# Window attention followed by a GRU-routed mixture-of-experts feed-forward block

A Trainium2 kernel in raw Bass, and a series of changes to it. Each change is traced through the code, then its result is given.

The printed part runs a GRU over 512 steps, in 32 tiles of 16 steps, and each step is split into two halves that use PSUM banks 0 and 1. The tensor engine multiplies fp16 high and low parts of the state and weights. The vector engine transposes and sums the gates and forms the new state, and the scalar engine applies sigmoid and tanh and stores each state in `history`. Once per tile the tensor engine transposes the stored states into banks 4 and 5, the scalar engine copies them into `routes` (the first four rows twice, as rows 8 to 11), and the vector engine takes dot products of those rows between its gate operations. Counting semaphores order the engines, and a set-up block raises several of them in advance so that the first step can start.

## The inputs

The reference program's inputs, by name, type and shape:

~~~text
L0_attn_x: float32 [8, 512, 128]
L0_attn_qkv_w: float32 [384, 128]
L0_attn_qkv_b: float32 [384]
L0_attn_rpb: float32 [16, 25]
L0_attn_proj_w: float32 [128, 128]
L0_attn_proj_b: float32 [128]
L0_ffn_gru_w_ih: float32 [3072, 128]
L0_ffn_gru_w_hh: float32 [3072, 1024]
L0_ffn_expr_w: float32 [1024, 128]
L0_ffn_ctx_w: float32 [1024, 128]
L0_ffn_ctx_b: float32 [1024]
L0_ffn_gate_w: float32 [8, 256, 128]
L0_ffn_up_w: float32 [8, 256, 128]
L0_ffn_down_w: float32 [8, 128, 256]
L0_ffn_shared_gate_w: float32 [256, 128]
L0_ffn_shared_up_w: float32 [256, 128]
L0_ffn_shared_down_w: float32 [128, 256]
~~~

## The kernel

This version passes the check below. Parts that the changes do not touch are left out, as marked.

~~~python
from contextlib import ExitStack
import concourse.bass as bass
from concourse import mybir
F32 = mybir.dt.float32
F16 = mybir.dt.float16
U32 = mybir.dt.uint32
ALU = mybir.AluOpType
ACT = mybir.ActivationFunctionType
AX_X = mybir.AxisListType.X
RMAX = bass.bass_isa.ReduceOp.max
RADD = bass.bass_isa.ReduceOp.add
P = 128
BANK = 512
def sandwich(nc, x, qkv_w, qkv_b, rpb, proj_w, proj_b, w_ih, w_hh, expr_w, ctx_w, ctx_b,
             gate_w, up_w, down_w, sgate_w, sup_w, sdown_w, out):
    B, L, C = x.shape
    HEADS = rpb.shape[0]
    K = (rpb.shape[1] + 1) // 2
    NS = K // 2
    HD = C // HEADS
    QSCALE = float(HD) ** -0.5
    TOK = B * L
    TPS = L // P
    G = w_hh.shape[1]
    GM = G // P
    CH = GM
    NEXP = gate_w.shape[0]
    FF = gate_w.shape[1]
    FC = FF // P
    NE = NEXP + 1
    SP_T = P // B
    NT = TOK // P
    HALF = CH // 2
    WIN = K * HEADS
    EPS = 1e-5
    assert C == P and B * 4 == 32 and G == NEXP * P and GM == 8
    x2_dram = nc.dram_tensor("x2_scratch", (B, L, C), F32, kind="Internal").ap()
    hs_dram = nc.dram_tensor("hs_scratch", (L, P, CH * B), F32, kind="Internal").ap()
    ctx = ExitStack()
    with ctx:
        def sb(name, shape, dt=F32):
            return ctx.enter_context(nc.sbuf_tensor(name, shape, dt))
        def sem(name):
            return ctx.enter_context(nc.semaphore(name))
        psum = ctx.enter_context(nc.psum_tensor("psum", [P, 8, BANK], F32))
# ... lines 46 to 126 left out
            def _(pool):
                nc.gpsimd.memset(ident[:, :], 0.0).then_inc(zeroed, 1)
                nc.gpsimd.memset(spread[:, :, :], 0.0).then_inc(zeroed, 1)
                nc.gpsimd.memset(head_of[:, :], 1.0).then_inc(zeroed, 1)
                nc.gpsimd.memset(eps[:, :], EPS)
                pool.wait_ge(zeroed, 3)
                nc.gpsimd.affine_select(out=ident[:, :], in_=ident[:, :], compare_op=ALU.not_equal, fill=1.0,
                                        base=0, pattern=[[-1, P]], channel_multiplier=1).then_inc(consts, 1)
                sv = spread[:, :, :].rearrange("p j (h d) -> p j h d", h=HEADS)
                nc.gpsimd.affine_select(out=sv, in_=sv, compare_op=ALU.not_equal, fill=1.0, base=0,
                                        pattern=[[-HEADS, P // HEADS], [-1, HEADS], [0, HD]],
                                        channel_multiplier=1).then_inc(consts, 1)
                nc.gpsimd.affine_select(out=head_of[:, :], in_=head_of[:, :], compare_op=ALU.is_ge, fill=0.0,
                                        base=0, pattern=[[-HD, HEADS]], channel_multiplier=1).then_inc(consts, 1)
                pool.wait_ge(consts, 3)
                nc.gpsimd.affine_select(out=head_of[:, :], in_=head_of[:, :], compare_op=ALU.is_ge, fill=0.0,
                                        base=HD - 1, pattern=[[HD, HEADS]], channel_multiplier=-1).then_inc(consts, 1)
            @block.tensor
            def _(pe):
                pe.wait_ge(consts, 1)
                landed = [0, 0]
                for n, (q, parts, _) in enumerate(small):
                    landed[q] += 16 * len(parts)
                    pe.wait_ge(raw_in[q], landed[q])
                    if n >= 2:
                        pe.wait_ge(raw_out, n - 1)
                    for m in range(sum(k for _, k in parts)):
                        last = nc.tensor.transpose(psum[:, 2 * q + m // 4, (m % 4) * P:(m % 4 + 1) * P],
                                                   raw[q][:, m * P:(m + 1) * P], ident[:, :])
                    last.then_inc(raw_tr, 1)
            @block.scalar
            def _(act):
                for n, (q, parts, dst) in enumerate(small):
                    act.wait_ge(raw_tr, n + 1)
                    for h in range(sum(k for _, k in parts) // 4):
                        last = nc.scalar.copy(dst[:, h * BANK:(h + 1) * BANK], psum[:, 2 * q + h, :])
                    last.then_inc(raw_out, 1)
                act.wait_ge(in_ready, 16 * (3 + B))
                nc.scalar.mul(qkv_bias[:, 0:1], qkv_bias[:, 0:1], QSCALE)
# ... lines 166 to 225 left out
        T_BANK, PROJ_BANK, PT_BANK = 3, 6, 7
# ... lines 227 to 253 left out
            def _(sp):
                for g in range(3):
                    sp.dma_start(raw[1][:, g * G:(g + 1) * G].rearrange("p (m k) -> p m k", k=C),
                                 ih_rows[:, g * GM:(g + 1) * GM, :]).then_inc(max_in[1], 16)
                load_hh(sp, 0, 0).then_inc(max_in[0], 16)
                def store(b):
                    sp.wait_ge(x2_done, b + 1)
                    sp.dma_start(x2_dram[bass.ds(b, 1)].rearrange("b (t p) c -> p (b t) c", p=P), x2).then_inc(x2_stored, 16)
                with sp.Fori(0, B - 1) as b:
                    store(b)
                    sp.wait_ge(max_read, b + 1)
                    load_hh(sp, 0, b + 1).then_inc(max_in[0], 16)
                sp.wait_ge(max_read, GM)
                load_hh(sp, 0, 0).then_inc(rec_in[0], 16)
                store(B - 1)
# ... lines 269 to 368 left out
            def _(pool):
                with pool.Fori(0, B) as b:
                    pool.wait_ge(qkv_done, 3 * b + 2)
                    for j in pooled:
                        for q_of, k_of in window_ops(j):
                            last = nc.gpsimd.tensor_tensor(q_of(att_prod[:, j, :]), q_of(qT), k_of(kT), ALU.mult)
                        last.then_inc(qk_pool, 1)
                pool.wait_ge(top_row, 1)
                nc.gpsimd.partition_all_reduce(w_all[:, :], w_top[:, :], P, RMAX).then_inc(top_all, 1)
# ... lines 378 to 506 left out
            def _(sp):
                with sp.Fori(0, GM // 2 - 1) as i:
                    sp.wait_ge(rec_tr, 6 * i + 3)
                    load_hh(sp, 1, i + HALF).then_inc(rec_in[1], 16)
                    sp.wait_ge(rec_tr, 6 * i + 6)
                    load_hh(sp, 0, i + 1).then_inc(rec_in[0], 16)
                sp.wait_ge(rec_tr, 3 * GM - 3)
                load_hh(sp, 1, GM - 1).then_inc(rec_in[1], 16)
# ... lines 515 to 523 left out
            def _(pe):
                for g in range(3):
                    for m in range(GM):
                        last = nc.tensor.transpose(by_group(g, m), raw[1][:, (g * GM + m) * P:(g * GM + m + 1) * P], ident[:, :])
                    last.then_inc(rec_tr, 1)
                with pe.Fori(0, GM // 2) as i:
                    for q in range(2):
                        pe.wait_ge(rec_in[q], 16 * i + 16)
                        for g in range(3):
                            pe.wait_ge(rec_lo, 6 * i + 3 * q + g + 1)
                            for c in range(CH):
                                last = nc.tensor.transpose(banks(g)[:, c, :], raw[q][:, g * G + c * P:g * G + (c + 1) * P], ident[:, :])
                            last.then_inc(rec_tr, 1)
            @block.scalar
            def _(act):
                for g in range(3):
                    act.wait_ge(rec_tr, g + 1)
                    for h in range(2):
                        last = nc.scalar.activation(w_ih_s[:, 0, :, ih_place(g, h), :], halves(g, h), ACT.Copy, scale=scale_f[:, 0:1])
                    last.then_inc(rec_hi, 1)
                with act.Fori(0, GM // 2) as i:
                    for q in range(2):
                        for g in range(3):
                            act.wait_ge(rec_tr, 6 * i + 3 * q + g + 4)
                            nc.scalar.activation(w_hh_s[:, 0, q, :, g, bass.ds(i * 32, 32)],
                                                 in_groups(g), ACT.Copy, scale=scale_f[:, 0:1]).then_inc(rec_hi, 1)
            @block.vector
            def _(dve):
                for g in range(3):
                    dve.wait_ge(rec_hi, g + 1)
                    for h in range(2):
                        last = nc.vector.scalar_tensor_tensor(w_ih_s[:, 1, :, ih_place(g, h), :], halves(g, h), scale_f[:, 0:1],
                                                              w_ih_s[:, 0, :, ih_place(g, h), :], ALU.mult, ALU.subtract)
                    last.then_inc(rec_lo, 1)
                with dve.Fori(0, GM // 2) as i:
                    for q in range(2):
                        for g in range(3):
                            dve.wait_ge(rec_hi, 6 * i + 3 * q + g + 4)
                            hi, lo = (w_hh_s[:, s, q, :, g, bass.ds(i * 32, 32)] for s in range(2))
                            nc.vector.scalar_tensor_tensor(lo, in_groups(g), scale_f[:, 0:1], hi,
                                                           ALU.mult, ALU.subtract).then_inc(rec_lo, 1)
        HB = HALF * B
        NSHIFT = NEXP // 2 + 1
        WRAP = NEXP + NSHIFT - 1
        h_parts = sb("h_parts", [P, 2, CH, 4 * B], F16)
        x_now = sb("x_now", [P, 4 * B], F16)
        state = sb("state", [P, 2, CH * B, 3])
        turned = sb("turned", [P, 2, 2, P])
        gates = sb("gates", [P, 2, 2, HB])
        xn_turned = sb("xn_turned", [P, 2 * P])
        n_terms = sb("n_terms", [P, 2, CH * B, 3])
        neg_unscale = sb("neg_unscale", [P, 1])
        r_by = sb("r_by", [P, 2, HB, 3])
        pre_n = sb("pre_n", [P, 2, HB, 3])
        w_by = sb("w_by", [P, 2, HB, 3])
        x_mean = sb("x_mean", [P, B])
        history = sb("history", [P, CH, 2, SP_T, B], F16)
        ident_16 = sb("ident_16", [P, P], F16)
        x_tile = sb("x_tile", [P, P])
        routes = sb("routes", [P, 2, WRAP, P])
        products = sb("products", [P, NSHIFT + 2, P])
        gram_now = sb("gram_now", [P, NEXP, NSHIFT + 2])
        gram = sb("gram", [P, NT + 2, NEXP, NSHIFT + 2])
        xn_ps = sem("xn_ps")
        xn_read = sem("xn_read")
        xn_ready = sem("xn_ready")
        mean_done = sem("mean_done")
        h0_ps = sem("h0_ps")
        h0_top = sem("h0_top")
        h0_all = sem("h0_all")
        h_scaled = sem("h_scaled")
        x_first = sem("x_first")
        cleared = sem("cleared")
        x_staged = sem("x_staged")
        x_used = sem("x_used")
        def two(name):
            return [sem(name + "A"), sem(name + "B")]
        h_ready, bank_free, gates_ps = two("h_ready"), two("bank_free"), two("gates_ps")
        r_turned, z_turned, r_in, z_in = two("r_turned"), two("z_turned"), two("r_in"), two("z_in")
        r_done, w_done, pre_done, n_done = two("r_done"), two("w_done"), two("pre_done"), two("n_done")
        new_state, negated, hi_done = two("new_state"), two("negated"), two("hi_done")
        kept = sem("kept")
        tile_ps = sem("tile_ps")
        tile_read = sem("tile_read")
        wrap_read = sem("wrap_read")
        tile_staged = sem("tile_staged")
        expr_ps = sem("expr_ps")
        expr_read = sem("expr_read")
        dots_done = sem("dots_done")
        gram_kept = sem("gram_kept")
        def part(parts, i):
            return parts.rearrange("p c (b f) -> p c b f", f=4)[:, :, :, i]
        def by_chunk(a):
            return a.rearrange("p (c b) -> p c b", b=B)
        def state_products(pe):
            for c in range(CH):
                for s in range(2):
                    last = nc.tensor.matmul(psum[:, 4 + c // 4, (c % 4) * P:(c % 4 + 1) * P],
                                            history[:, c, s, :, :].rearrange("p t b -> p (t b)"), ident_16[:, :],
                                            start=(s == 0), stop=(s == 1))
            return last
        def expr_products(e):
            return nc.tensor.matmul(psum[:, 6 + e // 4, (e % 4) * P:(e % 4 + 1) * P], x_tile[:, :],
                                    exprT[:, e * P:(e + 1) * P], start=True, stop=True)
        def state_copy(lo, bank):
            return nc.scalar.activation(routes[:, 0, lo:lo + 4, :].rearrange("p e d -> p (e d)"), psum[:, bank, :],
                                        ACT.Copy, scale=h_unscale_f[:, 0:1])
        def expr_copies():
            for h in range(2):
                last = nc.scalar.copy(routes[:, 1, 4 * h:4 * h + 4, :].rearrange("p e d -> p (e d)"), psum[:, 6 + h, :])
            return last
        def dot(e, k):
            a, b_ = ((routes[:, 0, e, :], routes[:, 0, e + k, :]) if k < NSHIFT
                     else (routes[:, k - NSHIFT, e, :], routes[:, 1, e, :]))
            return nc.vector.tensor_tensor_reduce(products[:, k, :], a, b_, 1.0, 0.0, ALU.mult, ALU.add, gram_now[:, e, k:k + 1])
        def keep_dots(slot):
            return nc.vector.tensor_copy(gram[:, bass.ds(slot, 1), :, :].rearrange("p a e s -> p (a e) s"), gram_now[:, :, :])
        def tokens(i):
            return xn2T[:, i * TOK // 4:(i + 1) * TOK // 4].rearrange("p (t b) -> p t b", b=B)
        def token_part(i, k):
            return x_parts[:, i * L // 4:(i + 1) * L // 4, k * B:(k + 1) * B]
        with nc.Block() as block:
            @block.gpsimd
            def _(pool):
                nc.gpsimd.memset(h_parts[:, :, :, :], 0.0).then_inc(cleared, 1)
                nc.gpsimd.memset(x_parts[:, L + 1, :], 0.0)
                nc.gpsimd.memset(x_parts[:, L, :], 0.0)
                nc.gpsimd.memset(history[:, :, :, :, :], 0.0)
                nc.gpsimd.memset(x_tile[:, :], 0.0)
                nc.gpsimd.memset(routes[:, :, :, :], 0.0)
                nc.gpsimd.memset(gram_now[:, :, :], 0.0)
                for slot, value in ((0, 0.0), (1, 1.0), (2, 0.0)):
                    nc.gpsimd.memset(r_by[:, :, :, slot], value)
                nc.gpsimd.memset(w_by[:, :, :, 0], 0.0)
                nc.gpsimd.memset(w_by[:, :, :, 2], 0.0)
                nc.gpsimd.memset(w_by[:, :, :, 1], 1.0).then_inc(cleared, 1)
                nc.gpsimd.tensor_copy(ident_16[:, :], ident[:, :])
                pool.wait_ge(h0_top, 1)
                nc.gpsimd.partition_all_reduce(h_all[:, :], w_top[:, :], P, RMAX).then_inc(h0_all, 1)
            @block.scalar
            def _(act):
                act.wait_ge(h_scaled, 1)
                for i in range(4):
                    nc.scalar.activation(token_part(i, 0), tokens(i), ACT.Copy, scale=h_scale_f[:, 0:1]).then_inc(x_first, 1)
            @block.vector
            def _(dve):
                nc.vector.tensor_reduce(x_mean[:, :], xn2T[:, :].rearrange("p (t b) -> p b t", b=B), axis=AX_X, op=ALU.add)
                dve.drain()
                nc.vector.tensor_scalar(x_mean[:, :], x_mean[:, :], 1.0 / L, None, ALU.mult).then_inc(mean_done, 1)
                dve.wait_ge(h0_ps, 1)
                dve.wait_ge(cleared, 2)
                first_h = state[:, 0, :, 2]
                full = by_chunk(first_h)
                nc.vector.tensor_tensor(full, by_chunk(psum[:, 0, 0:CH * B]),
                                        ctx_bias[:, :].unsqueeze(2).to_broadcast([P, CH, B]), ALU.add)
                dve.drain()
                nc.vector.tensor_reduce(w_top[:, :], first_h, axis=AX_X, op=ALU.max,
                                        apply_absolute_value=True).then_inc(h0_top, 1)
                dve.wait_ge(h0_all, 1)
                nc.vector.tensor_scalar(h_all[:, :], h_all[:, :], 1.0, None, ALU.max)
                dve.drain()
                nc.vector.tensor_scalar(h_exp[:, :], h_all[:, :].bitcast(U32), 0x7F800000, None, ALU.bitwise_and)
                dve.drain()
                nc.vector.tensor_scalar(h_scale[:, :], h_exp[:, :], -1.0, float(266 << 23), ALU.mult, ALU.add)
                nc.vector.tensor_scalar(h_unscale[:, :], h_exp[:, :], float(12 << 23), None, ALU.subtract)
                dve.drain().then_inc(h_scaled, 1)
                nc.vector.tensor_tensor(unscale[:, :], w_unscale[:, :].bitcast(F32), h_unscale_f, ALU.mult)
                nc.vector.tensor_scalar(first_h, first_h, h_scale_f[:, 0:1], None, ALU.mult)
                for half in range(2):
                    nc.vector.tensor_scalar(w_by[:, half, :, 1], w_by[:, half, :, 1], h_scale_f[:, 0:1], None, ALU.mult)
                dve.drain()
                nc.vector.tensor_scalar(neg_unscale[:, :], unscale[:, :], -1.0, None, ALU.mult)
                nc.vector.tensor_scalar(state[:, 0, :, 1], first_h, -1.0, None, ALU.mult)
                nc.vector.tensor_copy(part(h_parts[:, 0, :, :], 0), full)
                dve.drain()
                nc.vector.tensor_tensor(part(h_parts[:, 0, :, :], 1), full, part(h_parts[:, 0, :, :], 0), ALU.subtract)
                for i in range(4):
                    dve.wait_ge(x_first, i + 1)
                    nc.vector.scalar_tensor_tensor(token_part(i, 1), tokens(i), h_scale_f[:, 0:1], token_part(i, 0),
                                                   ALU.mult, ALU.subtract)
                dve.drain()
                for half in range(2):
                    dve.sem_inc(h_ready[half], 1)
                    dve.sem_inc(bank_free[half], 1)
                    dve.sem_inc(negated[half], 1)
                dve.sem_inc(kept, 2)
                dve.sem_inc(wrap_read, 1)
            @block.tensor
            def _(pe):
                pe.wait_ge(mean_done, 1)
                for c in range(CH):
                    last = nc.tensor.matmul(psum[:, 0, c * B:(c + 1) * B], ctxT[:, c * P:(c + 1) * P], x_mean[:, :], start=True, stop=True)
                last.then_inc(h0_ps, 1)
                pe.wait_ge(cleared, 2)
                for e in range(NEXP):
                    last = expr_products(e)
                last.then_inc(expr_ps, 1)
        with nc.Block() as block:
            PAIRS = SP_T // 2
            XN_BANK = 2
            EARLY = 2
            EXPR_FROM = 4
            def over_tiles(eng, step):
                with eng.Fori(0, NT) as n:
                    for k in range(SP_T):
                        step(n, k)
            def staged(t, tokens_of):
                return nc.gpsimd.tensor_copy(x_now[:, :].rearrange("p (b q s) -> p q s b", q=2, s=2),
                                             tokens_of.rearrange("p t (s b) -> p t s b", s=2)).then_inc(x_staged, 1)
            @block.gpsimd
            def _(pool):
                staged(0, x_parts[:, 0:2, :])
                def step(n, k):
                    if k == 0:
                        pool.wait_ge(expr_ps, n + 1)
                        nc.gpsimd.tensor_copy(x_tile[:, :], xn2T[:, bass.ds(n * P, P)]).then_inc(tile_staged, 1)
                    if k % 2 == 0:
                        pool.wait_ge(x_used, n * PAIRS + k // 2 + 1)
                        staged(2, x_parts[:, bass.ds(n * SP_T + k + 2, 2), :])
                over_tiles(pool, step)
            @block.tensor
            def _(pe):
                def state_share(q, half, chunks):
                    for c in chunks:
                        for s in range(2):
                            for j in range(4):
                                last = nc.tensor.matmul(psum[32 * j:32 * j + 32, half, 0:3 * P], h_parts[:, q, c, :],
                                                        w_hh_s[:, s, half, 4 * c + j, :, :].rearrange("p g r -> p (g r)"),
                                                        start=False, stop=(c == CH - 1 and s == 1), skip_group_check=True)
                    return last
                def token_products(columns, place):
                    for s in range(2):
                        for j in range(4):
                            last = nc.tensor.matmul(psum[32 * j:32 * j + 32, columns, 0:2 * P], x_now[:, :],
                                                    w_ih_s[:, s, j, place:place + 2, :].rearrange("p g r -> p (g r)"),
                                                    start=(s == 0), stop=False, skip_group_check=True)
                    return last
                def token_share(half):
                    return token_products(half, 2 + 2 * half)
                def token_n():
                    token_products(XN_BANK, 0).then_inc(xn_ps, 1)
                pe.wait_ge(x_staged, 1)
                token_n()
                def step(n, k):
                    q = k % 2
                    t1 = n * SP_T + k + 1
                    if q == 0:
                        pe.wait_ge(bank_free[0], t1)
                        token_share(0)
                    else:
                        pe.wait_ge(x_staged, n * PAIRS + k // 2 + 2)
                        pe.wait_ge(xn_read, n * PAIRS + k // 2 + 1)
                        token_n()
                    pe.wait_ge(h_ready[0], t1)
                    state_share(q, 0, range(0, HALF))
                    pe.wait_ge(bank_free[1], t1)
                    if q == 0:
                        token_share(1).then_inc(x_used, 1)
                    state_share(q, 1, range(0, EARLY))
                    pe.wait_ge(h_ready[1], t1)
                    state_share(q, 0, range(HALF, CH)).then_inc(gates_ps[0], 1)
                    state_share(q, 1, range(EARLY, CH)).then_inc(gates_ps[1], 1)
                    if k == 0:
                        pe.wait_ge(kept, n * SP_T + 2)
                        pe.wait_ge(wrap_read, n + 1)
                        state_products(pe).then_inc(tile_ps, 1)
                    if EXPR_FROM <= k < EXPR_FROM + NEXP:
                        e = k - EXPR_FROM
                        if e == 0:
                            pe.wait_ge(tile_staged, n + 1)
                            pe.wait_ge(expr_read, n + 1)
                        last = expr_products(e)
                        if e == NEXP - 1:
                            last.then_inc(expr_ps, 1)
                over_tiles(pe, step)
            @block.vector
            def _(dve):
                def summed(q, half, g):
                    by_part = turned[:, half, g, :].rearrange("p (k f) -> p k f", f=4)
                    return nc.vector.tensor_tensor(gates[:, half, g, :], by_part[:, :, 2 * q], by_part[:, :, 2 * q + 1], ALU.add)
                def row(triples):
                    return triples.rearrange("p k three -> p (k three)")
                def turn_xn(pairs):
                    dve.wait_ge(xn_ps, pairs)
                    nc.vector.transpose(xn_turned[:, :], psum[:, XN_BANK, 0:2 * P]).then_inc(xn_read, 1)
                def sum_xn(pairs):
                    dve.wait_ge(xn_read, pairs)
                    by_part = xn_turned[:, :].rearrange("p (k q s) -> p q k s", q=2, s=2)
                    nc.vector.tensor_tensor(n_terms[:, :, :, 2], by_part[:, :, :, 0], by_part[:, :, :, 1],
                                            ALU.add).then_inc(xn_ready, 1)
                def to_gates(t1, q, half):
                    bank = psum[:, half, 0:3 * P].rearrange("p (g r) -> p g r", g=3)
                    here = slice(half * HB, (half + 1) * HB)
                    dve.wait_ge(gates_ps[half], t1)
                    nc.vector.transpose(turned[:, half, 0, :], bank[:, 0, :]).then_inc(r_turned[half], 1)
                    nc.vector.transpose(turned[:, half, 1, :], bank[:, 1, :]).then_inc(z_turned[half], 1)
                    dve.wait_ge(r_turned[half], t1)
                    summed(q, half, 0).then_inc(r_in[half], 1)
                    nc.vector.transpose(n_terms[:, :, here, 0:2].rearrange("p q k s -> p k q s"), bank[:, 2, :]).then_inc(bank_free[half], 1)
                    dve.wait_ge(z_turned[half], t1)
                    summed(q, half, 1).then_inc(z_in[half], 1)
                def to_candidate(t1, q, half):
                    here = slice(half * HB, (half + 1) * HB)
                    dve.wait_ge(r_done[half], t1)
                    dve.wait_ge(bank_free[half], t1 + 1)
                    nc.vector.tensor_tensor_scan(row(pre_n[:, half, :, :]), row(r_by[:, half, :, :]), row(n_terms[:, q, here, :]),
                                                 0.0, ALU.mult, ALU.add).then_inc(pre_done[half], 1)
                def to_state(t1, q, half):
                    here = slice(half * HB, (half + 1) * HB)
                    parts = h_parts[:, 1 - q, half * HALF:(half + 1) * HALF, :]
                    full = by_chunk(state[:, 1 - q, here, 2])
                    dve.wait_ge(n_done[half], t1)
                    dve.wait_ge(w_done[half], t1)
                    dve.wait_ge(negated[half], t1)
                    nc.vector.tensor_tensor_scan(row(state[:, 1 - q, here, :]), row(w_by[:, half, :, :]), row(state[:, q, here, :]),
                                                 0.0, ALU.mult, ALU.add).then_inc(new_state[half], 1)
                    dve.wait_ge(new_state[half], t1)
                    nc.vector.tensor_copy(part(parts, 2 * (1 - q)), full).then_inc(hi_done[half], 1)
                    dve.wait_ge(hi_done[half], t1)
                    nc.vector.tensor_tensor(part(parts, 2 * (1 - q) + 1), full, part(parts, 2 * (1 - q)), ALU.subtract).then_inc(h_ready[half], 1)
                def step(n, k):
                    q = k % 2
                    t1 = n * SP_T + k + 1
                    e = (k // 2 - 1) % NEXP
                    to_gates(t1, q, 0)
                    to_candidate(t1, q, 0)
                    if k == 2:
                        dve.wait_ge(tile_read, n + 1)
                    if k == 3:
                        dve.wait_ge(expr_read, n + 1)
                    if k == 6:
                        dve.wait_ge(wrap_read, n + 2)
                    dot(e, 1 if q == 0 else NSHIFT)
                    dve.wait_ge(kept, t1)
                    to_state(t1, q, 0)
                    to_gates(t1, q, 1)
                    to_candidate(t1, q, 1)
                    dot(e, 2 if q == 0 else NSHIFT + 1)
                    to_state(t1, q, 1)
                    if q == 0:
                        dot(e, 3)
                        dot(e, 4)
                    else:
                        turn_xn(n * PAIRS + k // 2 + 2)
                        last = dot(e, 0)
                        if k == 1:
                            last.then_inc(dots_done, 1)
                        sum_xn(n * PAIRS + k // 2 + 2)
                        if k == 1:
                            dve.wait_ge(dots_done, n + 1)
                            keep_dots(n).then_inc(gram_kept, 1)
                            dve.wait_ge(gram_kept, n + 1)
                        dve.wait_ge(xn_ready, n * PAIRS + k // 2 + 2)
                turn_xn(1)
                sum_xn(1)
                dve.wait_ge(xn_ready, 1)
                over_tiles(dve, step)
            @block.scalar
            def _(act):
                by_unscale = nc.scalar.alloc_register("by_unscale")
                by_neg_unscale = nc.scalar.alloc_register("by_neg_unscale")
                nc.scalar.reg_load(by_unscale, unscale[0:1, 0:1].bitcast(U32))
                nc.scalar.reg_load(by_neg_unscale, neg_unscale[0:1, 0:1].bitcast(U32))
                nc.scalar.preload_act_table(ACT.Sigmoid)
                def step(n, k):
                    q = k % 2
                    t1 = n * SP_T + k + 1
                    for half in range(2):
                        here = slice(half * HB, (half + 1) * HB)
                        act.wait_ge(r_in[half], t1)
                        nc.scalar.activation(r_by[:, half, :, 2], gates[:, half, 0, :], ACT.Sigmoid,
                                             scale=by_unscale).then_inc(r_done[half], 1)
                        act.wait_ge(z_in[half], t1)
                        nc.scalar.activation(w_by[:, half, :, 2], gates[:, half, 1, :], ACT.Sigmoid,
                                             scale=by_neg_unscale).then_inc(w_done[half], 1)
                        act.wait_ge(pre_done[half], t1)
                        nc.scalar.activation(state[:, q, here, 0], pre_n[:, half, :, 2], ACT.Tanh,
                                             scale=by_unscale).then_inc(n_done[half], 1)
                        act.wait_ge(new_state[half], t1)
                        nc.scalar.mul(state[:, 1 - q, here, 1], state[:, 1 - q, here, 2], -1.0).then_inc(negated[half], 1)
                    act.wait_ge(h_ready[1], t1 + 1)
                    if k == 0:
                        act.wait_ge(tile_ps, n + 1)
                    now = h_parts[:, 1 - q, :, :].rearrange("p c (b f) -> p c f b", f=4)[:, :, 2 * (1 - q):2 * (2 - q), :]
                    nc.scalar.copy(history[:, :, :, k, :], now).then_inc(kept, 1)
                    if k == 1:
                        act.wait_ge(dots_done, n + 1)
                        state_copy(0, 4)
                        state_copy(4, 5).then_inc(tile_read, 1)
                    if k == 2:
                        act.wait_ge(expr_ps, n + 1)
                        expr_copies().then_inc(expr_read, 1)
                    if k == 3:
                        state_copy(NEXP, 4).then_inc(wrap_read, 1)
                over_tiles(act, step)
        taken[0] = 0
        expT = carve(NE, 6, P)
        mix = carve(NT, NEXP)
        ew_in = [sem("ew_in0"), sem("ew_in1")]
        ew_tr = sem("ew_tr")
        ew_out = sem("ew_out")
        last_ps = sem("last_ps")
        last_read = sem("last_read")
        last_dots = sem("last_dots")
        last_kept = sem("last_kept")
        loads = []
        for kind, (w, sw) in enumerate(((gate_w, sgate_w), (up_w, sup_w), (down_w, sdown_w))):
            for lo in range(0, NEXP, 4):
                loads.append((kind, lo, 4, w[lo:lo + 4]))
            loads.append((kind, NEXP, 1, sw.unsqueeze(0)))
        with nc.Block() as block:
            @block.sync
            def _(sp):
                for n, (kind, lo, ne, w) in enumerate(loads):
                    if n >= 2:
                        sp.wait_ge(ew_tr, n - 1)
                    if kind < 2:
                        sp.dma_start(raw[n % 2][:, 0:2 * ne * P].rearrange("p (e k) -> p e k", k=P), w.rearrange("e (f p) k -> p (e f) k", p=P)).then_inc(ew_in[n % 2], 16)
                    else:
                        sp.dma_start(raw[n % 2][:, 0:2 * ne * P].rearrange("p (e k) -> p e k", k=FF), w.rearrange("e p k -> p e k")).then_inc(ew_in[n % 2], 16)
            @block.tensor
            def _(pe):
                state_products(pe).then_inc(last_ps, 1)
                for n, (kind, lo, ne, w) in enumerate(loads):
                    pe.wait_ge(ew_in[n % 2], 16 * (n // 2 + 1))
                    if n >= 2:
                        pe.wait_ge(ew_out, n - 1)
                    for m in range(2 * ne):
                        last = nc.tensor.transpose(psum[:, 2 * (n % 2) + m // 4, (m % 4) * P:(m % 4 + 1) * P],
                                                   raw[n % 2][:, m * P:(m + 1) * P], ident[:, :])
                    last.then_inc(ew_tr, 1)
            @block.scalar
            def _(act):
                act.wait_ge(last_ps, 1)
                act.wait_ge(last_dots, 1)
                state_copy(0, 4)
                state_copy(4, 5)
                state_copy(NEXP, 4)
                act.wait_ge(expr_ps, NT + 1)
                expr_copies().then_inc(last_read, 1)
                for n, (kind, lo, ne, w) in enumerate(loads):
                    act.wait_ge(ew_tr, n + 1)
                    for h in range((ne + 1) // 2):
                        k = min(2, ne - 2 * h)
                        last = nc.scalar.copy(expT[:, lo + 2 * h:lo + 2 * h + k, 2 * kind:2 * kind + 2, :],
                                              psum[:, 2 * (n % 2) + h, 0:2 * k * P].rearrange("p (e f r) -> p e f r", e=k, f=2))
                    last.then_inc(ew_out, 1)
            @block.vector
            def _(dve):
                for k in range(NSHIFT + 2):
                    last = dot(NEXP - 1, k)
                last.then_inc(last_dots, 1)
                dve.wait_ge(last_dots, 1)
                keep_dots(NT).then_inc(last_kept, 1)
                dve.wait_ge(last_kept, 1)
                dve.wait_ge(last_read, 1)
                for e in range(NEXP):
                    for k in range(NSHIFT + 2):
                        dot(e, k)
                    dve.drain()
                keep_dots(NT + 1)
                dve.drain()
        dots = gram[:, 2:NT + 2, :, :]
        wrap = NEXP // 2
        def wide(name, n=NEXP):
            return carve(NT, n)
        length = wide("length")
        inv12 = wide("inv12", NEXP + wrap)
        e_len = wide("e_len")
        gsq = carve(NT, NEXP + wrap)
        row_sq = wide("row_sq")
        tmp = wide("tmp")
        tmp2 = wide("tmp2")
        score = wide("score")
        best = wide("best")
        best_at = carve(NT, NEXP).bitcast(U32)
        best_f = wide("best_f")
        places = carve(NEXP)
        pen = carve(4)
        pair = carve(NT, 4)
        roots_done = sem("roots_done")
        row_summed = sem("row_summed")
        row_root = sem("row_root")
        penalty_part = sem("penalty_part")
        penalty_sum = sem("penalty_sum")
        places_set = sem("places_set")
# ... lines 1010 to 1097 left out
        QT = BANK // P
        RING = 3
        UNITS = NE * FC
# ... lines 1101 to 1121 left out
        with nc.Block() as block:
            @block.sync
            def _(sp):
                sp.sem_inc(y_done, 1)
                sp.sem_inc(y_stored, 16 * QT)
                with sp.Fori(0, NT // QT) as i:
                    sp.wait_ge(y_done, i + 1)
                    for t in range(QT):
                        sp.dma_start(x2_in[:, t, :], token_rows(x2_dram, i * QT + t)).then_inc(x2t_in, 16)
                    sp.wait_ge(y_done, i + 2)
                    for t in range(QT):
                        sp.dma_start(token_rows(out, i * QT + t), y_out[:, t, :]).then_inc(y_stored, 16)
                sp.wait_ge(y_stored, 16 * NT + 16 * QT)
            @block.tensor
            def _(pe):
                pe.sem_inc(hid_done, RING)
                pe.sem_inc(down_read, 2)
                with pe.Fori(0, NT // QT) as i:
                    toks = xn2T[:, bass.ds(i * BANK, BANK)]
                    def down(e):
                        pe.wait_ge(hid_done, UNITS * i + FC * (e + 1) + RING)
                        pe.wait_ge(down_read, NE * i + e + (2 if e == 0 else 1))
                        for t in range(QT):
                            for f in range(FC):
                                last = nc.tensor.matmul(psum[:, 6 + e % 2, t * P:(t + 1) * P],
                                                        hid[(FC * e + f) % (2 * FC)][:, t * P:(t + 1) * P],
                                                        expT[:, e, 4 + f, :], start=(f == 0), stop=(f == FC - 1))
                        last.then_inc(down_ps, 1)
                    for e in range(NE):
                        for f in range(FC):
                            u = FC * e + f
                            pe.wait_ge(hid_done, UNITS * i + u + 1)
                            for k in range(2):
                                last = nc.tensor.matmul(psum[:, 2 * (u % RING) + k, :], expT[:, e, FC * k + f, :], toks,
                                                        start=True, stop=True)
                            last.then_inc(gate_ps, 1)
                        if e >= 1:
                            down(e - 1)
                    down(NE - 1)
            @block.scalar
            def _(act):
                def roots(n):
                    act.wait_ge(f_var, n)
                    nc.scalar.activation(std[:, 0, :], mv[:, 0, :, 1], ACT.Sqrt, bias=eps[:, 0:1]).then_inc(f_std, 1)
                def chunk(i, follows):
                    for u in range(UNITS):
                        act.wait_ge(gate_ps, UNITS * i + u + 1)
                        act.wait_ge(hid_done, UNITS * i + u + 1)
                        nc.scalar.activation(hid_a[u % RING], psum[:, 2 * (u % RING), :], ACT.Silu).then_inc(silu_done, 1)
                        if follows and u == FC:
                            roots(i)
                        if not follows and u == 2 * FC - 1:
                            score_roots(act)
                length_roots()
                over_chunks(act, chunk)
                roots(NT // QT)
            @block.gpsimd
            def _(pool):
                score_sums(pool)
# ... lines 1181 to 1234 left out
_INS = ['L0_attn_x', 'L0_attn_qkv_w', 'L0_attn_qkv_b', 'L0_attn_rpb', 'L0_attn_proj_w', 'L0_attn_proj_b',
        'L0_ffn_gru_w_ih', 'L0_ffn_gru_w_hh', 'L0_ffn_expr_w', 'L0_ffn_ctx_w', 'L0_ffn_ctx_b', 'L0_ffn_gate_w',
        'L0_ffn_up_w', 'L0_ffn_down_w', 'L0_ffn_shared_gate_w', 'L0_ffn_shared_up_w', 'L0_ffn_shared_down_w']
_OUTS = [((8, 512, 128), 'float32')]
def kernel(**inputs):
# ... lines 1240 to 1245 left out
    for name in _INS:
        a = _np.ascontiguousarray(inputs[name])
        arrays[f"in_{name}_dram"] = a
        args.append(nc.dram_tensor(f"in_{name}_dram", a.shape, _mybir.dt.from_np(a.dtype), kind="ExternalInput").ap())
    for i, (shape, dtype) in enumerate(_OUTS):
        dt = _mybir.dt.from_np(_np.dtype(dtype))
        args.append(nc.dram_tensor(f"out_{i}_dram", shape, dt, kind="ExternalOutput").ap())
# ... lines 1253 to 1257 left out
~~~

## The check

Each version is built for the chip and then run in the instruction-level simulator with its race detector on. The run must end, and the outputs must be finite and agree with the reference within bounds. A version can fail by a data race (a PSUM bank conflict among them), a semaphore race, a deadlock, NaN or inf, wrong values, a read of memory that it has not written, or a refusal by the build. The simulator fills memory that was never written with NaN and refuses most reads of bytes that still belong to an earlier tile.

## Change 1, to the kernel above

~~~diff
--- before.py
+++ after.py
@@ -707,7 +707,6 @@
                     dve.sem_inc(bank_free[half], 1)
                     dve.sem_inc(negated[half], 1)
                 dve.sem_inc(kept, 2)
-                dve.sem_inc(wrap_read, 1)
             @block.tensor
             def _(pe):
                 pe.wait_ge(mean_done, 1)
~~~

The change removes the vector engine's `dve.sem_inc(wrap_read, 1)` from the set-up block and leaves both waits on `wrap_read` as they were. Two things are to be checked: whether the tensor engine's `wait_ge(wrap_read, n + 1)` at `k == 0` can be met in every tile from the increments that remain, and whether the vector engine's `wait_ge(wrap_read, n + 2)` at `k == 6` can be met likewise.

The scalar engine raises `wrap_read` once per tile, by `state_copy(NEXP, 4).then_inc(wrap_read, 1)` at `k == 3`. Without the set-up line these are the only increments, so the count is 0 when tile 0 starts. There `pe.wait_ge(wrap_read, n + 1)` asks for 1, which only tile 0's own copy can give.

That copy lies behind the scalar engine's step 0, where `act.wait_ge(tile_ps, n + 1)` asks for 1. `tile_ps` is raised by `state_products(pe).then_inc(tile_ps, 1)`, the line directly behind the tensor engine's blocked wait. The tensor engine needs the scalar engine's step 3, and the scalar engine cannot leave step 0 without the tensor engine. The vector engine finishes step 0 and stops in step 1 at `dve.wait_ge(gates_ps[half], t1)`, which needs 2 where `gates_ps[0]` holds 1.

The vector wait at `k == 6` is short as well: tile 0 asks for 2 and its single copy gives 1. It is never reached, because all three engines stop in steps 0 and 1.

Verdict: it deadlocks.

Result: the version deadlocked.

~~~text
DeadlockException: Deadlock detected!
simulate(): machine quiescent with 51 timeline(s) still parked — deadlock:
  core 0 I-2507: parked on DeviceAcquire { device: Engine { engine: PE, component: WAIT_STAGE }, role: OTHER, parts: DeviceParts { mask: 65535, mode: 0 } }
  core 0 I-2507: parked on SemWait { wait: SyncWait { sync_type: semaphore, id: 189, ant_name: Some("wrap_read"), wait_mode: sem_ge_reg, wait_value: None, wait_reg: Some("PE_tmp_2504") }, receive_overhead_ns: 29 }
  core 0 I-2508: parked on DeviceAcquire { device: Engine { engine: PE, component: WAIT_STAGE }, role: OTHER, parts: DeviceParts { mask: 65535, mode: 0 } }
  core 0 I-2509: parked on DeviceAcquire { device: Engine { engine: PE, component: WAIT_STAGE }, role: OTHER, parts: DeviceParts { mask: 65535, mode: 0 } }
[cut]
~~~

## Change 2, to the kernel above

~~~diff
--- before.py
+++ after.py
@@ -707,7 +707,6 @@
                     dve.sem_inc(bank_free[half], 1)
                     dve.sem_inc(negated[half], 1)
                 dve.sem_inc(kept, 2)
-                dve.sem_inc(wrap_read, 1)
             @block.tensor
             def _(pe):
                 pe.wait_ge(mean_done, 1)
@@ -785,7 +784,7 @@
                     state_share(q, 1, range(EARLY, CH)).then_inc(gates_ps[1], 1)
                     if k == 0:
                         pe.wait_ge(kept, n * SP_T + 2)
-                        pe.wait_ge(wrap_read, n + 1)
+                        pe.wait_ge(wrap_read, n)
                         state_products(pe).then_inc(tile_ps, 1)
                     if EXPR_FROM <= k < EXPR_FROM + NEXP:
                         e = k - EXPR_FROM
@@ -852,7 +851,7 @@
                     if k == 3:
                         dve.wait_ge(expr_read, n + 1)
                     if k == 6:
-                        dve.wait_ge(wrap_read, n + 2)
+                        dve.wait_ge(wrap_read, n + 1)
                     dot(e, 1 if q == 0 else NSHIFT)
                     dve.wait_ge(kept, t1)
                     to_state(t1, q, 0)
~~~

The change removes the set-up increment of `wrap_read` and lowers by one the count in the tensor engine's wait at `k == 0` and the vector engine's wait at `k == 6`. Two things are to be checked: whether each wait on `wrap_read` still stands for the same `state_copy(NEXP, 4)` as before, and whether the first tile's `state_products` may run with no increment of `wrap_read` behind it.

`wrap_read` is now raised only by `state_copy(NEXP, 4).then_inc(wrap_read, 1)`, once per tile at `k == 3`. Before tile n the count is n, so `pe.wait_ge(wrap_read, n)` asks for the copies of tiles 0 to n - 1. At `k == 6` the vector engine asks for n + 1, the copies of tiles 0 to n. The count and both thresholds fell by one together, so each wait names the same copy. To finish its step 3 the scalar engine needs nothing that the vector engine raises after step 3, so the wait at `k == 6` is met.

In tile 0 the tensor engine's wait asks for 0 and passes. The removed increment stood for no copy: no earlier tile exists whose read of bank 4 has to finish. It also carried no other order, because `dve.sem_inc(kept, 2)` is the line before it on the same engine, and `pe.wait_ge(kept, n * SP_T + 2)` asks for exactly those 2 in tile 0. `state_products` therefore still starts after that point of the set-up.

Verdict: it passes the check.

Result: the version passed the check.

## Change 3, to the kernel above

~~~diff
--- before.py
+++ after.py
@@ -811,11 +811,14 @@
                     by_part = xn_turned[:, :].rearrange("p (k q s) -> p q k s", q=2, s=2)
                     nc.vector.tensor_tensor(n_terms[:, :, :, 2], by_part[:, :, :, 0], by_part[:, :, :, 1],
                                             ALU.add).then_inc(xn_ready, 1)
+                def turn_r(t1, half):
+                    dve.wait_ge(gates_ps[half], t1)
+                    nc.vector.transpose(turned[:, half, 0, :], psum[:, half, 0:P]).then_inc(r_turned[half], 1)
                 def to_gates(t1, q, half):
                     bank = psum[:, half, 0:3 * P].rearrange("p (g r) -> p g r", g=3)
                     here = slice(half * HB, (half + 1) * HB)
-                    dve.wait_ge(gates_ps[half], t1)
-                    nc.vector.transpose(turned[:, half, 0, :], bank[:, 0, :]).then_inc(r_turned[half], 1)
+                    if half == 0:
+                        turn_r(t1, 0)
                     nc.vector.transpose(turned[:, half, 1, :], bank[:, 1, :]).then_inc(z_turned[half], 1)
                     dve.wait_ge(r_turned[half], t1)
                     summed(q, half, 0).then_inc(r_in[half], 1)
@@ -839,6 +842,8 @@
                                                  0.0, ALU.mult, ALU.add).then_inc(new_state[half], 1)
                     dve.wait_ge(new_state[half], t1)
                     nc.vector.tensor_copy(part(parts, 2 * (1 - q)), full).then_inc(hi_done[half], 1)
+                    if half == 0:
+                        turn_r(t1, 1)
                     dve.wait_ge(hi_done[half], t1)
                     nc.vector.tensor_tensor(part(parts, 2 * (1 - q) + 1), full, part(parts, 2 * (1 - q)), ALU.subtract).then_inc(h_ready[half], 1)
                 def step(n, k):
~~~

The change puts the reset-gate transpose into `turn_r` and issues it for half 1 inside `to_state` of half 0, before the subtract that raises `h_ready[0]`. Two things are to be checked: whether `gates_ps[1]` can reach `t1` without that later `h_ready[0]` increment, and whether `turned[:, 1, 0, :]` is overwritten only after the previous step's `summed` has read it.

In step `t1` the tensor engine waits for `h_ready[0]`, `bank_free[1]` and `h_ready[1]`, all at `t1`. The set-up raised each by 1 and every finished step adds 1, so all three stand at `t1` before this step's `to_state`. The step's own subtract would raise `h_ready[0]` to `t1 + 1`, which only the next step asks for. `to_gates` of half 0 has already seen `gates_ps[0]` at `t1`, and `state_share(q, 1, range(EARLY, CH)).then_inc(gates_ps[1], 1)` follows that increment with no wait between. So `turn_r(t1, 1)` gets its count.

`turned[:, 1, 0, :]` is read by `summed(q, half, 0).then_inc(r_in[half], 1)`. In the previous step the scalar engine waited for that `r_in[1]` before it raised `r_done[1]`, and the vector engine waited for `r_done[1]` in `to_candidate`. The old reader is thus finished before the new transpose. In `to_gates` of half 1 the two other transposes come after the `gates_ps[1]` wait inside `turn_r`, and `r_turned[1]` is raised once per step.

Verdict: it passes the check.

Result: the version passed the check.

## Change 4, on top of change 3

~~~diff
--- before.py
+++ after.py
@@ -842,8 +842,6 @@
                                                  0.0, ALU.mult, ALU.add).then_inc(new_state[half], 1)
                     dve.wait_ge(new_state[half], t1)
                     nc.vector.tensor_copy(part(parts, 2 * (1 - q)), full).then_inc(hi_done[half], 1)
-                    if half == 0:
-                        turn_r(t1, 1)
                     dve.wait_ge(hi_done[half], t1)
                     nc.vector.tensor_tensor(part(parts, 2 * (1 - q) + 1), full, part(parts, 2 * (1 - q)), ALU.subtract).then_inc(h_ready[half], 1)
                 def step(n, k):
~~~

The change removes the call `turn_r(t1, 1)` from `to_state`, leaving the call for half 0 in `to_gates` as the only use of `turn_r`. Two things are to be checked: whether `r_turned[1]` is still raised once per step for the wait in `to_gates`, and whether the half 1 transposes of PSUM still follow a wait on `gates_ps[1]`.

`r_turned[half]` is raised only inside `turn_r`, and the one remaining call is `turn_r(t1, 0)`, under `if half == 0:`. `r_turned[1]` is therefore never raised, while `dve.wait_ge(r_turned[half], t1)` asks for 1 in step 0 of half 1. The vector engine would park there, but one instruction stands before that wait.

That instruction is `nc.vector.transpose(turned[:, half, 1, :], bank[:, 1, :])`, which reads bank 1 for half 1. The only wait on `gates_ps[1]` went with the call. The vector engine's latest tie to the tensor engine is `gates_ps[0]` at `t1`, raised by `state_share(q, 0, range(HALF, CH))`. After that increment the tensor engine still issues `state_share(q, 1, range(EARLY, CH))`: 6 chunks, 2 parts and 4 column groups, 48 matmuls into `psum[32 * j:32 * j + 32, half, 0:3 * P]` of bank 1.

Nothing orders those writes and the z transpose. The Trainium skill (PSUM — Partial Sum Buffer) states that two engines on one bank and quadrant at once collide. The race is met before the missing `r_turned[1]`.

Verdict: it fails with a data race.

Result: the version failed with a data race.

~~~text
PsumBankConflict: PSUM bank conflict (core 0): DVE READ(psum) and the earlier PE WRITE(psum) both use PSUM bank 1, partitions 0-31, and nothing orders them: the earlier instruction is PE instruction #1489 and engine DVE is only synchronized with PE instructions through #1444. Two engines may not access one 2048-byte PSUM bank within the same 32-partition quadrant at the same time, reads included and whether or not their bytes overlap (here partitions 0-31 on PE and 0-127 on DVE): the bank is one single-ported RAM per partition and the hardware does not arbitrate. On trn2 the NEFF runs to completion and NRT reports TRAINIUM_NC_ERROR_TYPE_PSUM_COLLISION (NRT_EXEC_COMPLETED_WITH_ERR, code 1004), a colliding read can return corrupted data and a colliding Activation or DVE write is mostly dropped; measured for every pairing of a PE write, an Activation read or write and a DVE read or write in one block, clean across quadrants and across banks. Order the two with a semaphore wait, or put them on different banks. (neuron-cc's scheduler fences such pairs, in a pass concourse does not run; Tile serializes the accesses to each PSUM bank.)
[cut]
~~~

## Change 5, to the kernel above

~~~diff
--- before.py
+++ after.py
@@ -852,7 +852,7 @@
                     if k == 3:
                         dve.wait_ge(expr_read, n + 1)
                     if k == 6:
-                        dve.wait_ge(wrap_read, n + 2)
+                        dve.wait_ge(wrap_read, n + 1)
                     dot(e, 1 if q == 0 else NSHIFT)
                     dve.wait_ge(kept, t1)
                     to_state(t1, q, 0)
~~~

The change lowers the vector engine's wait at `k == 6` from `wrap_read` at `n + 2` to `n + 1`, with the set-up increment kept. Two things are to be checked: whether the first `dot` that reads a tile's own `routes[:, 0, NEXP:, :]` is ordered after that tile's `state_copy(NEXP, 4)`, and whether the scalar engine's in-order increments that `step` awaits cover that copy's completion.

With the set-up increment kept, a count of n + 1 is reached by the copies of tiles 0 to n - 1 alone, so the wait at `k == 6` no longer names this tile's copy. `state_copy(NEXP, 4)` writes rows 8 to 11. A `dot` reads row `e + k` with a shift of at most 4, so rows from 8 on need `e` of 4 or more. At `k == 0`, where `e` is 7, the dots still take the previous tile's rows, since this tile's copies follow `act.wait_ge(dots_done, n + 1)`. From `k == 2` on `e = (k // 2 - 1) % NEXP` counts up from 0 and becomes 4 at `k == 10`, so the first read of this tile's rows from 8 on is `dot(e, 4)` at the end of that step.

Before it, step 10 passes `dve.wait_ge(kept, t1)` with `t1` = 16n + 11. The set-up gave 2, so 16n + 9 scalar copies into `history` are finished, through `k == 8` of this tile. The scalar engine issues `state_copy(NEXP, 4)` at `k == 3`, ahead of the `history` copies of steps 4 to 8. The Trainium skill (PSUM — Partial Sum Buffer) gives the scalar engine a strict FIFO queue and has an instruction's increment fire on its completion. The rows are written before they are read.

Verdict: it passes the check.

Result: the version passed the check.

## Change 6, to the kernel above

~~~diff
--- before.py
+++ after.py
@@ -785,7 +785,7 @@
                     state_share(q, 1, range(EARLY, CH)).then_inc(gates_ps[1], 1)
                     if k == 0:
                         pe.wait_ge(kept, n * SP_T + 2)
-                        pe.wait_ge(wrap_read, n + 1)
+                        pe.wait_ge(wrap_read, n)
                         state_products(pe).then_inc(tile_ps, 1)
                     if EXPR_FROM <= k < EXPR_FROM + NEXP:
                         e = k - EXPR_FROM
~~~

The change lowers the tensor engine's wait before `state_products` from `wrap_read` at `n + 1` to `n`, with the set-up increment kept. Two things are to be checked: whether the wait for `kept` at `n * SP_T + 2` places `state_products` after the previous tile's `state_copy(NEXP, 4)` has read bank 4, and whether the previous tile's read of bank 5 is likewise finished.

With the set-up increment kept, `pe.wait_ge(wrap_read, n)` is met by that 1 and the copies of tiles 0 to n - 2, so it no longer names the previous tile's copy. The line before it is `pe.wait_ge(kept, n * SP_T + 2)`. `kept` received 2 in the set-up and then 1 per step from the copy into `history`, so this wait needs 16n finished steps. The last of them is `k == 15` of tile n - 1. In that tile the scalar engine issued `state_copy(NEXP, 4)` at `k == 3`, twelve steps ahead of that copy on its strict FIFO queue. The increment rides on the later instruction and fires on its completion, so bank 4 has been read.

Bank 5 is read by `state_copy(4, 5).then_inc(tile_read, 1)` at `k == 1`, beside `state_copy(0, 4)`. Both stand still earlier on the same queue, so the same `kept` count covers them. In tile 0 no earlier tile's read exists, and `kept` asks for the set-up's 2. `state_products` overwrites banks 4 and 5 after their readers.

Verdict: it passes the check.

Result: the version passed the check.

## Change 7, on top of change 6

~~~diff
--- before.py
+++ after.py
@@ -707,7 +707,6 @@
                     dve.sem_inc(bank_free[half], 1)
                     dve.sem_inc(negated[half], 1)
                 dve.sem_inc(kept, 2)
-                dve.sem_inc(wrap_read, 1)
             @block.tensor
             def _(pe):
                 pe.wait_ge(mean_done, 1)
~~~

The change removes the set-up increment of `wrap_read`, in a version where the tensor engine waits for `n` and the vector engine for `n + 2`. Two things are to be checked: whether the tensor engine's wait at `k == 0` still names the previous tile's `state_copy(NEXP, 4)`, and whether the vector engine's wait at `k == 6` can be met before the scalar engine needs that engine's further progress.

Only `state_copy(NEXP, 4).then_inc(wrap_read, 1)` now raises `wrap_read`, once per tile at `k == 3`. Before tile n the count is n, and `pe.wait_ge(wrap_read, n)` asks for n. It names the previous tile's copy again, and in tile 0 it asks for 0, so this place holds.

At `k == 6` of tile 0 `dve.wait_ge(wrap_read, n + 2)` asks for 2, and tile 0's copy has given 1. The second increment comes at `k == 3` of tile 1. In step 6 of tile 0 the scalar engine reaches `act.wait_ge(new_state[half], t1)` for half 0 and needs 7. `new_state[0]` stands at 6, because the seventh scan is in the `to_state` that follows the vector engine's blocked wait. The vector engine waits for the scalar engine's next tile, and the scalar engine waits for the vector engine's step 6.

The tensor engine finishes step 6 and stops in step 7 at `pe.wait_ge(h_ready[0], t1)`. It needs 8, and `h_ready[0]` holds 7: 1 from the set-up and 6 from steps 0 to 5.

Verdict: it deadlocks.

Result: the version deadlocked.

~~~text
DeadlockException: Deadlock detected!
simulate(): machine quiescent with 47 timeline(s) still parked — deadlock:
  core 0 I-3430: parked on DeviceAcquire { device: Engine { engine: PE, component: WAIT_STAGE }, role: OTHER, parts: DeviceParts { mask: 65535, mode: 0 } }
  core 0 I-3430: parked on SemWait { wait: SyncWait { sync_type: semaphore, id: 158, ant_name: Some("h_readyA"), wait_mode: sem_ge_reg, wait_value: None, wait_reg: Some("PE_tmp_3427") }, receive_overhead_ns: 29 }
  core 0 I-3431: parked on DeviceAcquire { device: Engine { engine: PE, component: WAIT_STAGE }, role: OTHER, parts: DeviceParts { mask: 65535, mode: 0 } }
  core 0 I-3432: parked on DeviceAcquire { device: Engine { engine: PE, component: WAIT_STAGE }, role: OTHER, parts: DeviceParts { mask: 65535, mode: 0 } }
[cut]
~~~
